# A change to a kernel

A Trainium2 kernel in Tile for eight cores. Each change is traced through the code before it is run; then its result is given, and at the end why.

## The inputs

From the reference program:

~~~python
kernel_name = 'mk_recurrent_d1_jaxref_r8_281d79'
~~~

The reference program's inputs, by name, type and shape, before any split over the cores:

~~~text
L0_attn_x: bfloat16 [16, 256, 128]
L0_attn_Wq: bfloat16 [128, 128]
L0_attn_Aq: bfloat16 [128, 8]
L0_attn_Bq: bfloat16 [8, 128]
L0_attn_Wk: bfloat16 [128, 128]
L0_attn_Ak: bfloat16 [128, 8]
L0_attn_Bk: bfloat16 [8, 128]
L0_attn_Wv: bfloat16 [128, 128]
L0_attn_Av: bfloat16 [128, 8]
L0_attn_Bv: bfloat16 [8, 128]
L0_attn_Wp: bfloat16 [128, 128]
L0_ffn_W1: bfloat16 [8, 128, 512]
L0_ffn_b1: bfloat16 [8, 512]
L0_ffn_W2: bfloat16 [8, 512, 128]
L0_ffn_b2: bfloat16 [8, 128]
L0_ffn_Wr: bfloat16 [128, 8]
L0_ffn_br: bfloat16 [8]
~~~

## The kernel

This version passes the check below.

~~~python
import numpy as np
import ml_dtypes
import concourse.bass as bass
import concourse.tile as tile
from concourse import mybir
from concourse.libnrt import PhysicalAddress, get_dma_mask_from_physical, logical_to_physical_core_id
BF = mybir.dt.bfloat16
F16 = mybir.dt.float16
F32 = mybir.dt.float32
ACTF = mybir.ActivationFunctionType
OP = mybir.AluOpType
AX = mybir.AxisListType
NEG = -1.0e30
MROW = 11
MSC = 64.0
def input_shard_spec():
    return {"L0_attn_x": (("core_a", "core_b", "hbm"), None, None)}
def _bc(ap, axis, n):
    shape = list(ap.shape)
    shape[axis] = n
    return ap.broadcast_to(shape)
def _consts():
    ident = np.eye(128)
    k = np.arange(32)[:, None]
    c = np.arange(32)[None, :]
    u = np.arange(224)[None, :]
    tri1 = np.where((c > k) | (k == 31), NEG, 0.0)
    win1 = np.where(k == 31, u < 96, (u - 96 == k)).astype(np.float64)
    tri2 = np.where((k > c) | (k == 0), NEG, 0.0)
    win2 = np.where(k == 0, u >= 128, (u - 96 == k)).astype(np.float64)
    mc = np.tile(np.concatenate([tri1, tri2, win1, win2], axis=1), (4, 1))
    jt = np.zeros((128, 256))
    for p in range(128):
        if p % 32 in (8, 9, 10):
            jt[p] = np.arange(256)
        if p % 32 == MROW:
            jt[p] = MSC
    start = 2.0 ** (-(2.0 ** (-(4 - 3))))
    slopes = [np.float32(start * start**i) for i in range(16)]
    al = np.zeros((128, 4), np.float32)
    for g in range(4):
        for r in range(4):
            s = np.float32(slopes[4 * g + r])
            for k in range(3):
                part = np.float32(s.astype(ml_dtypes.bfloat16))
                al[32 * r + 8 + k, g] = -part
                s = np.float32(s - part)
    rank = np.tile(8.0 - np.arange(8), (128, 1))
    return (
        np.concatenate([ident, al, rank], axis=1).astype(ml_dtypes.bfloat16),
        np.concatenate([jt, mc], axis=1).astype(ml_dtypes.bfloat16),
    )
def kernel(tc, ins, outs):
    nc = tc.nc
    x_d = ins["L0_attn_x"]
    out = outs[0]
    ca_np, cb_np = _consts()
    ca_d = nc.inline_tensor(ca_np, name="ca")
    cb_d = nc.inline_tensor(cb_np, name="cb")
    with (
        tc.sbuf_pool(name="s", bufs=1) as s,
        tc.sbuf_pool(name="w", bufs=2) as w,
        tc.psum_pool(name="pa", bufs=2) as pa,
        tc.psum_pool(name="pf", bufs=2) as pf,
        tc.psum_pool(name="py", bufs=1) as py,
        tc.psum_pool(name="pm", bufs=1) as pm,
    ):
        x = s.tile([128, 2, 2, 128], BF, name="x")
        ca = s.tile([128, 140], BF, name="ca")
        cb = s.tile([128, 768], BF, name="cb")
        la = s.tile([128, 3, 32], BF, name="la")
        lb = s.tile([128, 128], BF, name="lb")
        wqkv = s.tile([128, 3, 128], BF, name="wqkv")
        wp = s.tile([128, 128], BF, name="wp")
        wr = s.tile([128, 8], BF, name="wr")
        br = s.tile([128, 8], BF, name="br")
        b1 = s.tile([8, 512], BF, name="b1")
        b2 = s.tile([8, 128], BF, name="b2")
        w1 = s.tile([128, 8, 512], BF, name="w1")
        w2 = s.tile([128, 8, 4, 128], BF, name="w2")
        nc.vector.memset(la[:], 0.0)
        nc.sync.dma_start(out=x[:], in_=x_d[:, :, :].rearrange("b (p c) d -> p b c d", c=2))
        nc.scalar.dma_start(out=ca[:], in_=ca_d[:, :])
        for i, n in enumerate("qkv"):
            (nc.sync, nc.sync, nc.scalar)[i].dma_start(out=la[:, i, 0:8], in_=ins["L0_attn_A" + n][:, :])
            nc.gpsimd.dma_start(out=lb[32 * i : 32 * i + 8, :], in_=ins["L0_attn_B" + n][:, :])
        for i, n in enumerate("qkv"):
            (nc.scalar, nc.sync, nc.sync)[i].dma_start(out=wqkv[:, i], in_=ins["L0_attn_W" + n][:, :])
        nc.sync.dma_start(out=wr[:], in_=ins["L0_ffn_Wr"][:, :])
        nc.sync.dma_start(out=cb[:], in_=cb_d[:, :])
        nc.gpsimd.dma_start(out=br[:], in_=_bc(ins["L0_ffn_br"][:].unsqueeze(0), 0, 128))
        nc.sync.dma_start(out=b1[:], in_=ins["L0_ffn_b1"][:, :])
        nc.sync.dma_start(out=wp[:], in_=ins["L0_attn_Wp"][:, :])
        for h in range(2):
            es = slice(4 * h, 4 * h + 4)
            nc.sync.dma_start(out=w1[:, es], in_=ins["L0_ffn_W1"][es].rearrange("e d h -> d e h"))
            nc.sync.dma_start(out=w2[:, es], in_=ins["L0_ffn_W2"][es].rearrange("e (p c) d -> p e c d", c=4))
        nc.sync.dma_start(out=b2[:], in_=ins["L0_ffn_b2"][:, :])
        ident = ca[:, 0:128]
        alb = ca[:, 128:132]
        rank = ca[:, 132:140]
        jt = cb[:, 0:256]
        tri = cb[:, 256:320].rearrange("p (m c) -> p m c", m=2)
        win = cb[:, 320:768].rearrange("p (m u) -> p m u", m=2)
        tiny = s.tile([128, 4], F32, name="tiny")
        mhalf = s.tile([128, 4], F32, name="mhalf")
        wz = s.tile([128, 512], BF, name="wz")
        every = [s.tile([128, 7, 256], BF, name=f"every{b}") for b in range(2)]
        nc.vector.memset(tiny[:], 1.0)
        nc.vector.memset(wz[:], 0.0)
        tiny3 = s.tile([128, 4], F32, name="tiny3")
        nc.scalar.activation(tiny3[:], tiny[:], ACTF.Exp)
        nc.gpsimd.memset(mhalf[:], -0.5)
        psel = s.tile([128, 16, 32], BF, name="psel")
        nc.vector.memset(psel[:], 0.0)
        nc.vector.memset(every[0][:], 0.0)
        nc.vector.memset(every[1][:, 3:7], 0.0)
        nc.gpsimd.memset(every[1][:, 0:3], 0.0)
        ones = s.tile([128, 128], BF, name="ones")
        nc.gpsimd.memset(ones[:], 1.0)
        nc.gpsimd.tensor_copy(psel[:, :, 0:8], ident.rearrange("p (h d) -> p h d", d=8))
        psel = psel[:].rearrange("p h d -> p (h d)")
        nm = [s.tile([128, 128], BF, name=f"nm{i}") for i in range(2)]
        for i in range(2):
            nc.gpsimd.memset(nm[i][:], 0.0)
        v1 = s.tile([128, 4, 16, 9], F16, name="v1")
        pz = py.tile([128, 512], F32, name="pz", tag="y")
        for _ in range(7):
            nc.tensor.matmul(pz[:], wz[:, 0:128], wz[:], start=True, stop=True)
        al = s.tile([128, 4], F32, name="al")
        st = s.tile([128, 4, 6], F32, name="st")
        mv = s.tile([128, 4, 2], F32, name="mv")
        ve = s.tile([128, 4], F32, name="ve")
        rstd = s.tile([128, 4], F32, name="rstd")
        nmr = s.tile([128, 1], F32, name="nmr")
        xn = s.tile([128, 4, 128], F16, name="xn")
        xc = x[:].rearrange("p b c d -> p (b c) d")
        aT = s.tile([96, 128], BF, name="aT")
        xT = s.tile([128, 4, 128], BF, name="xT")
        we = s.tile([128, 3, 128], F16, name="we")
        wqT = s.tile([128, 512], F16, name="wqT")
        wkT = s.tile([128, 512], F16, name="wkT")
        wvT = s.tile([128, 128], F16, name="wvT")
        xnT = s.tile([128, 2, 256], F16, name="xnT")
        xnT2 = xnT[:].rearrange("d b t -> d (b t)")
        wpT = s.tile([128, 128], BF, name="wpT")
        lg = s.tile([128, 5, 8], F32, name="lg")
        lgc = s.tile([128, 4, 8], F32, name="lgc")
        lmx = s.tile([128, 4], F32, name="lmx")
        eqm = s.tile([128, 4, 8], F32, name="eqm")
        idx = s.tile([128, 4], BF, name="idx")
        idxb = s.tile([128, 2, 256], BF, name="idxb")
        b1T = s.tile([128, 4, 8], F32, name="b1T")
        qT = [s.tile([128, 2, 256], F16, name=f"qT{g}") for g in range(4)]
        kT = [s.tile([128, 2, 256], F16, name=f"kT{g}") for g in range(4)]
        with tc.manual_schedule(
            engines={mybir.EngineType.PE, mybir.EngineType.DVE, mybir.EngineType.Activation, mybir.EngineType.Pool}
        ):
            for c in range(4):
                nc.vector.bn_stats(st[:, c], xc[:, c])
            for c in range(4):
                nc.vector.bn_aggr(mv[:, c], st[:, c])
            nc.vector.tensor_scalar(ve[:], mv[:, :, 1], 1e-5, None, OP.add)
            nc.gpsimd.tensor_tensor(rstd[:], ve[:], mhalf[:], OP.pow)
            nc.vector.tensor_copy(al[:], alb)
            paT = pf.tile([96, 128], BF, name="paT", tag="f")
            nc.tensor.transpose(paT[:], la[:].rearrange("p n r -> p (n r)"), ident)
            nc.scalar.activation(aT[:], paT[:], ACTF.Copy, scale=2.0)
            pt = pf.tile([128, 4, 128], BF, name="pt", tag="f")
            for c in range(4):
                nc.tensor.transpose(pt[:, c], xc[:, c], ident)
            nc.scalar.copy(xT[:], pt[:])
            pab = pa.tile([128, 2, 512], F32, name="pab", tag="a")
            pav = pm.tile([128, 128], F32, name="pav", tag="m")
            for i in range(3):
                dst = pab[:, i, 0:128] if i < 2 else pav[:]
                nc.tensor.matmul(dst, aT[32 * i : 32 * i + 8, :], lb[32 * i : 32 * i + 8, :], start=True, stop=True)
            nc.vector.tensor_tensor(we[:, 0:2], pab[:, :, 0:128], wqkv[:, 0:2], OP.add)
            pwq = pf.tile([128, 512], F32, name="pwq", tag="f")
            nc.tensor.matmul(pwq[:], we[:, 0], psel, start=True, stop=True)
            pwk = pf.tile([128, 512], F32, name="pwk", tag="f")
            nc.tensor.matmul(pwk[:], we[:, 1], psel, start=True, stop=True)
            prl = pa.tile([128, 2, 512], F32, name="prl", tag="a")
            rl = prl[:, 0, 0:40].rearrange("p (n e) -> p n e", e=8)
            for c in range(4):
                nc.tensor.matmul(rl[:, c], xT[:, c], wr[:], start=True, stop=True)
            nc.tensor.matmul(rl[:, 4], ones[:], wr[:], start=True, stop=True)
            nc.vector.scalar_tensor_tensor(nmr[:], mv[:, 3:4, 0], -1.0, rstd[:, 3:4], OP.mult, OP.mult)
            nc.scalar.activation(xn[:, 3], xc[:, 3], ACTF.Identity, bias=nmr[:], scale=rstd[:, 3:4])
            for c in range(3):
                nc.vector.tensor_scalar(xn[:, c], xc[:, c], mv[:, c, 0:1], rstd[:, c : c + 1], OP.subtract, OP.mult)
            nc.vector.tensor_tensor(we[:, 2], pav[:], wqkv[:, 2], OP.add)
            ptn0 = py.tile([128, 2, 128], F32, name="ptn0", tag="y")
            ptn1 = pm.tile([128, 2, 128], F32, name="ptn1", tag="m")
            for c in range(2):
                nc.tensor.matmul(ptn0[:, c], xn[:, c], ident, start=True, stop=True)
            nc.tensor.matmul(ptn1[:, 1], xn[:, 3], ident, start=True, stop=True)
            nc.tensor.matmul(ptn1[:, 0], xn[:, 2], ident, start=True, stop=True)
            nc.scalar.activation(wqT[:], pwq[:], ACTF.Copy, scale=1.0 / np.sqrt(8.0))
            nc.vector.tensor_copy(wkT[:], pwk[:])
            nc.scalar.copy(xnT[:, 0].rearrange("d (p c) -> d p c", c=2), ptn0[:].rearrange("d c p -> d p c"))
            nc.vector.tensor_copy(xnT[:, 1].rearrange("d (p c) -> d p c", c=2), ptn1[:].rearrange("d c p -> d p c"))
            nc.scalar.copy(lg[:], rl)
            nc.gpsimd.tensor_tensor(lgc[:], _bc(mv[:, :, 0:1], 2, 8), _bc(lg[:, 4:5], 1, 4), OP.mult)
            nc.gpsimd.tensor_tensor(lgc[:], lg[:, 0:4], lgc[:], OP.subtract)
            nc.gpsimd.tensor_tensor(lgc[:], lgc[:], _bc(rstd[:].unsqueeze(2), 2, 8), OP.mult)
            nc.gpsimd.tensor_tensor(lgc[:], lgc[:], _bc(br[:].unsqueeze(1), 1, 4), OP.add)
            nc.gpsimd.memset(v1[:], 1.0)
            def qk(g):
                pool, tag = ((pf, "f"), (pf, "f")) if g % 2 == 0 else ((py, "y"), (pm, "m")), None
                (p0, t0), (p1, t1) = pool
                pq = p0.tile([128, 512], F32, name="pq", tag=t0)
                pk = p1.tile([128, 512], F32, name="pk", tag=t1)
                nc.tensor.matmul(pq[:], wqT[:, g * 128 : g * 128 + 128], xnT2, start=True, stop=True)
                nc.tensor.matmul(pk[:], wkT[:, g * 128 : g * 128 + 128], xnT2, start=True, stop=True)
                nc.scalar.activation(
                    qT[g][:].rearrange("p b t -> p (b t)"), pq[:], ACTF.Identity, bias=al[:, g : g + 1]
                )
                nc.vector.tensor_tensor(
                    kT[g][:], pk[:].rearrange("p (b t) -> p b t", b=2), _bc(jt.unsqueeze(1), 1, 2), OP.add
                )
            qk(0)
            nc.vector.tensor_reduce(lmx[:], lgc[:], axis=AX.X, op=OP.max)
            nc.vector.tensor_tensor(eqm[:], lgc[:], _bc(lmx[:].unsqueeze(2), 2, 8), OP.is_equal)
            nc.gpsimd.tensor_tensor(eqm[:], eqm[:], _bc(rank.unsqueeze(1), 1, 4), OP.mult)
            qk(1)
            nc.vector.tensor_reduce(idx[:], eqm[:], axis=AX.X, op=OP.max)
            pwv = pa.tile([128, 2, 512], F32, name="pwv", tag="a")
            nc.tensor.matmul(pwv[:, 0, 0:128], we[:, 2], ident, start=True, stop=True)
            b1v = b1[:].rearrange("e (p c) -> e p c", c=4)
            for c in range(4):
                nc.tensor.matmul(pwv[:, 1, 8 * c : 8 * c + 8], b1v[:, :, c], ident[0:8, 0:8], start=True, stop=True)
            pwp = pwv[:, 1, 64:128].bitcast(BF)
            nc.tensor.transpose(pwp, wp[:], ident)
            nc.scalar.activation(wpT[:], pwp, ACTF.Copy, scale=0.5)
            nc.scalar.copy(wvT[:], pwv[:, 0, 0:128])
            nc.scalar.copy(b1T[:].rearrange("p c e -> p (c e)"), pwv[:, 1, 0:32])
            pidx = pf.tile([128, 2, 2, 128], F32, name="pidx", tag="f")
            for c in range(4):
                nc.tensor.matmul(
                    pidx[:, c // 2, c % 2], _bc(idx[:, c : c + 1], 1, 128), ident, start=True, stop=True
                )
            nc.scalar.copy(
                idxb[:].rearrange("d b (p c) -> d b c p", c=2), pidx[:]
            )
        xm = s.tile([128, 8, 512], BF, name="xm")
        idxb2 = idxb[:].rearrange("d b t -> d (b t)")
        def ffn_mask(e):
            mk = w.tile([128, 512], BF, name="mk", bufs=4)
            nc.vector.tensor_scalar(mk[:], idxb2, float(8 - e), None, OP.is_equal)
            nc.gpsimd.tensor_tensor(xm[:, e], mk[:], xnT2, OP.mult)
        def vproj():
            ps = pf.tile([128, 4, 128], F32, name="pv", tag="f")
            for c in range(4):
                nc.tensor.matmul(ps[:, c], xnT2[:, c * 128 : c * 128 + 128], wvT[:], start=True, stop=True)
            nc.scalar.copy(v1[:, :, :, 0:8], ps[:].rearrange("p c (h d) -> p c h d", d=8))
        yacc = {}
        hq = []
        def ffn_up(n, act):
            e, c = divmod(n, 4)
            w1v = w1[:, e].rearrange("d (p c) -> d p c", c=4)
            ps = pf.tile([128, 512], F32, name="ph", tag="f")
            nc.tensor.matmul(ps[:], w1v[:, :, c], xm[:, e], start=True, stop=True)
            h = w.tile([128, 512], BF, name="h", bufs=4)
            if act:
                nc.scalar.activation(h[:], ps[:], ACTF.Relu, bias=b1T[:, c, e : e + 1])
            else:
                nc.vector.tensor_scalar(h[:], ps[:], b1T[:, c, e : e + 1], 0.0, OP.add, OP.max)
            hq.append((e, c, h))
        def ffn_down():
            e, c, h = hq.pop(0)
            if "y" not in yacc:
                yacc["y"] = py.tile([128, 512], F32, name="yT", tag="y")
            yT = yacc["y"]
            nc.tensor.matmul(yT[:], w2[:, e, c], h[:], start=(e == 0 and c == 0), stop=False)
            if e == 7 and c == 3:
                ob = _bc(ones[0:8, 0:1], 1, 512)
                nc.tensor.matmul(yT[:], b2[:], ob, start=False, stop=True)
        mx = [s.tile([128, 4, 4, 3], F32, name=f"mx{b}") for b in range(2)]
        def rows(n):
            b, g, rr = n // 8, (n // 2) % 4, n % 2
            return b, g, rr
        def masks(S, k, r, m):
            rg = slice(32 * r, 32 * r + 32)
            for blk in range(4):
                dg = S[:, k].rearrange("p (n c) -> p n c", c=128)[:, 0:4:2, 32 * blk : 32 * blk + 32]
                yield dg, win[rg, m, 96 - 32 * blk : 224 - 32 * blk], _bc(tri[rg, m : m + 1], 1, 2)
        def s1(n):
            b, g, rr = rows(n)
            S = pa.tile([128, 2, 512], F32, name="S", tag="a")
            ops = []
            for k in range(2):
                r = 2 * rr + k
                q = qT[g][32 * r : 32 * r + MROW, b]
                kk = kT[g][32 * r : 32 * r + MROW, b]
                ops.append([
                    (S[:, k, 128:384], q[:, 128:256], kk[:, 0:256]),
                    (S[:, k, 0:128], q[:, 0:128], kk[:, 0:128]),
                    *masks(S, k, r, 0),
                ])
            return S, ops
        def emit(lists):
            for t, step in enumerate(zip(*lists)):
                for dst, lh, rh in step:
                    nc.tensor.matmul(dst, lh, rh, start=t == 0, stop=t == len(lists[0]) - 1, skip_group_check=True)
        def rowmax(n, S):
            b, g, rr = rows(n)
            nc.vector.tensor_reduce(
                mx[b][:, g, 2 * rr : 2 * rr + 2, :],
                S[:, :, 0:384].rearrange("p k (n c) -> p k n c", c=128),
                axis=AX.X,
                op=OP.max,
            )
        def fold(n):
            b, g, rr = rows(n)
            m = mx[b][:, g, 2 * rr : 2 * rr + 2]
            t = nm[n % 2]
            nc.vector.tensor_copy(t[:, 0:2], m[:, :, 0])
            nc.vector.tensor_tensor(t[:, 2:4], m[:, :, 1], m[:, :, 2], OP.max)
        mts = {}
        NDMA = 13
        sel4 = s.tile([128, 4], F16, name="sel4")
        nc.gpsimd.tensor_scalar(sel4[:], ident[:, 0:4], MSC, None, OP.mult)
        def fold_b(n):
            b, g, rr = rows(n)
            if "m" not in yacc:
                yacc["m"] = pm.tile([128, 512], F32, name="mall", tag="m")
            ps = yacc["m"][:, 384:448].bitcast(BF)
            nc.tensor.transpose(ps, nm[n % 2][:], ident)
            mt = w.tile([128, 128], F16, name="mT", bufs=4)
            nc.scalar.activation(mt[:], ps, ACTF.Copy, scale=-1.0 / MSC)
            if n < NDMA:
                p0 = 64 * rr + MROW
                for q in range(2):
                    nc.sync.dma_start(
                        out=qT[g][p0 : p0 + 33 : 32, b, 128 * q : 128 * q + 128], in_=mt[2 * q : 2 * q + 2, :]
                    )
            else:
                mts[n] = mt
        o = s.tile([128, 2, 2, 128], BF, name="o")
        oT = s.tile([128, 2, 256], BF, name="oT")
        pend = {}
        po = {}
        def s2(n):
            b, g, rr = rows(n)
            S = pa.tile([128, 2, 512], F32, name="S", tag="a")
            hi = MROW + 1 if n < NDMA else MROW
            ops = []
            for k in range(2):
                r = 2 * rr + k
                q = qT[g][32 * r : 32 * r + hi, b]
                kk = kT[g][32 * r : 32 * r + hi, b]
                ops.append([
                    (S[:, k, 0:256], kk[:, 0:128], q[:, 0:256]),
                    (S[:, k, 256:384], kk[:, 128:256], q[:, 128:256]),
                    *masks(S, k, r, 1),
                ])
            return S, ops
        def submax(n, S):
            if n >= NDMA:
                for k in range(2):
                    for blk in range(3):
                        c = k if blk == 0 else 2 + k
                        nc.tensor.matmul(
                            S[:, k, 128 * blk : 128 * blk + 128],
                            _bc(sel4[:, c : c + 1], 1, 128),
                            mts[n][:],
                            start=False,
                            stop=False,
                            skip_group_check=True,
                        )
        def probs(n, S):
            P = w.tile([128, 2, 384], F16, name="P", bufs=3)
            nc.scalar.activation(P[:], S[:, :, 0:384], ACTF.Exp)
            pend[n] = P
        def pv(n):
            b, g, rr = rows(n)
            P = pend.pop(n)
            if n % 8 == 0:
                po[b] = yacc["m"][:, 0:288].rearrange("p (q h d) -> p q h d", q=2, h=16)
            p = po[b]
            for k in range(2):
                hh = 4 * g + 2 * rr + k
                nc.tensor.matmul(p[:, 0, hh], P[:, k, 0:128], v1[:, 2 * b, hh], start=True, stop=True, skip_group_check=True)
                nc.tensor.matmul(p[:, 1, hh], P[:, k, 128:256], v1[:, 2 * b, hh], start=True, stop=False, skip_group_check=True)
                nc.tensor.matmul(p[:, 1, hh], P[:, k, 256:384], v1[:, 2 * b + 1, hh], start=False, stop=True, skip_group_check=True)
        def norm(b, h0, h1):
            p = po[b][:, :, h0:h1]
            rc = w.tile([128, 2, 16], F32, name="rc")
            r = rc[:, :, 0 : h1 - h0]
            nc.vector.reciprocal(r, p[:, :, :, 8])
            nc.vector.tensor_tensor(
                o[:, b].rearrange("p q (h d) -> p q h d", d=8)[:, :, h0:h1],
                p[:, :, :, 0:8],
                _bc(r.unsqueeze(3), 3, 8),
                OP.mult,
            )
        def norm_b(b):
            pt = pf.tile([128, 2, 128], BF, name="poT", tag="f")
            for qb in range(2):
                nc.tensor.transpose(pt[:, qb], o[:, b, qb], ident)
            nc.vector.tensor_copy(oT[:, b], pt[:].rearrange("d q t -> d (q t)"))
        th = s.tile([128, 512], F32, name="th")
        gT = s.tile([128, 2, 256], BF, name="gT")
        gt = s.tile([128, 2, 2, 128], BF, name="gt")
        def gate():
            yT = yacc["y"]
            nc.scalar.activation(th[:], yT[:], ACTF.Tanh, scale=0.5)
            nc.vector.scalar_tensor_tensor(gT[:].rearrange("d b t -> d (b t)"), th[:], 1.0, yT[:], OP.add, OP.mult)
        def gate_b():
            pt = pf.tile([128, 2, 2, 128], BF, name="pgt", tag="f")
            for b in range(2):
                gv = gT[:, b].rearrange("d (p c) -> d p c", c=2)
                for c in range(2):
                    nc.tensor.transpose(pt[:, b, c], gv[:, :, c], ident)
            nc.vector.tensor_copy(gt[:], pt[:])
        res = s.tile([128, 2, 2, 128], BF, name="res")
        def final(b):
            ps = pf.tile([128, 2, 128], F32, name="pao", tag="f")
            ov = oT[:, b].rearrange("d (p c) -> d p c", c=2)
            for c in range(2):
                nc.tensor.matmul(ps[:, c], ov[:, :, c], wpT[:], start=True, stop=True)
            t = w.tile([128, 2, 128], BF, name="t")
            nc.vector.tensor_tensor(t[:], ps[:], gt[:, b], OP.mult)
            nc.vector.tensor_tensor(res[:, b], t[:], x[:, b], OP.add)
        def send(cc, b):
            for arm in tc.SwitchCoreId([mybir.EngineType.Pool], n=256):
                base = arm.logical - arm.logical % 8
                rank_ = arm.logical % 8
                phys0 = logical_to_physical_core_id(base, arm.node_id_4) % 128
                if rank_ == 0:
                    inc = 0
                    for r in range(1, 8):
                        ph = logical_to_physical_core_id(base + r, arm.node_id_4) % 128
                        inc += bin(get_dma_mask_from_physical(ph, phys0)).count("1")
                    if b == 0:
                        cc.wait_entry_barrier(synchronizes=[e[:] for e in every])
                    cc.wait_inc(cc.sems[b], inc, acquire=[every[b][:]])
                else:
                    me = int(arm) % 128
                    pa0 = PhysicalAddress.from_phys(phys0)
                    cc.remote_dma(
                        every[b][:, rank_ - 1],
                        res[:, b].rearrange("p c d -> p (c d)"),
                        remote_sem=cc.sems[b],
                        pid=pa0.pnc,
                        routing_id=pa0.rid,
                        dma_engine_mask=get_dma_mask_from_physical(me, phys0),
                    )
        SK = 3
        N = 16
        st_ = {"f": 0}
        def up(*acts):
            for act in acts:
                if st_["f"] < 32:
                    ffn_up(st_["f"], act)
                    st_["f"] += 1
        def down(keep):
            while len(hq) > keep:
                ffn_down()
        with tc.collective(replica_groups=[list(range(8))], shared_outs=[e[:] for e in every], sems=2) as cc:
            with tc.manual_schedule(engines={mybir.EngineType.PE, mybir.EngineType.DVE, mybir.EngineType.Activation, mybir.EngineType.Pool}):
                for i in range(N):
                    j = i - SK
                    if i == 1:
                        pz = pa.tile([128, 2, 512], F32, name="pz2", tag="a")
                        for _ in range(4):
                            nc.tensor.matmul(pz[:, 0], wz[:, 0:128], wz[:], start=True, stop=True)
                    Sa, ops = s1(i)
                    Sb = None
                    if j >= 0:
                        Sb, ops2 = s2(j)
                        ops = ops + ops2
                    emit(ops)
                    if i >= 1:
                        fold_b(i - 1)
                    rowmax(i, Sa)
                    fold(i)
                    if j >= 0:
                        probs(j, Sb)
                    if i == 0:
                        ffn_mask(0)
                        qk(2)
                        qk(3)
                        ffn_mask(1)
                    if i == 1:
                        vproj()
                    if 1 <= i < 4:
                        ffn_mask(2 * i)
                        ffn_mask(2 * i + 1)
                    if 2 <= i < 7:
                        up(True)
                        down(1)
                    else:
                        down(0)
                    if j - 1 >= 0:
                        pv(j - 1)
                        if j - 1 == 7:
                            norm(0, 0, 16)
                        if j - 1 == 8:
                            norm_b(0)
                    if 2 <= i < 7:
                        up(False, True)
                    elif i >= 1:
                        up(True, False)
                down(0)
                gate()
                S13, ops = s2(13)
                emit(ops)
                submax(13, S13)
                probs(13, S13)
                fold_b(15)
                S14, ops = s2(14)
                emit(ops)
                submax(14, S14)
                probs(14, S14)
                pv(12)
                pv(13)
                norm(1, 0, 12)
                gate_b()
                S15, ops = s2(15)
                emit(ops)
                submax(15, S15)
                probs(15, S15)
                final(0)
                pv(14)
                pv(15)
                norm(1, 12, 16)
                norm_b(1)
                final(1)
            for b in range(2):
                send(cc, b)
        orow = out[:, :, :].rearrange("b (p c) d -> p b (c d)", c=2)
        nc.sync.dma_start(out=orow[:, 0:1], in_=res[:, 0:1].rearrange("p b c d -> p b (c d)"))
        nc.sync.dma_start(out=orow[:, 2:16:2], in_=every[0][:])
        nc.scalar.dma_start(out=orow[:, 1:2], in_=res[:, 1:2].rearrange("p b c d -> p b (c d)"))
        nc.scalar.dma_start(out=orow[:, 3:9:2], in_=every[1][:, 0:3])
        nc.sync.dma_start(out=orow[:, 9:16:2], in_=every[1][:, 3:7])
~~~

## The check

Each version is built for the chip and then run in the instruction-level simulator with its race detector on. The run must end, and the outputs must be finite and agree with the reference within bounds. A version can fail by a data race, a semaphore race, a deadlock, NaN or inf, wrong values, a read of memory that it has not written, or a refusal by the build. The simulator fills memory that was never written with NaN and refuses most reads of bytes that still belong to an earlier tile. Tile gives a tile its slot at its first write; tiles of one tag take their slots in the order in which the code first writes them, while other ready work may be reordered; a deadlock over slots is found when the kernel is built. The race detector takes semaphore waits and drains, with what follows from them, as order. Queue order serves between TensorE's matmuls and transposes, except in the row-tile case below; on another engine it does not order a compute instruction's write after an earlier compute instruction's read, whatever the distance. It also counts as data races, when nothing orders them, two engines on one PSUM bank and 32-partition quadrant, reads included; two matmuls from different row tiles of one tiling mode into one bank and quadrant; and two Pool instructions in which different Q7 cores both read or both write the same 16 partitions, the cores being counted from each operand's start partition. A wait on an engine's compute instruction covers its earlier compute instructions. Most reads of SBUF or PSUM bytes last written under another tensor's name are refused, padding included.

## Change 1, to the kernel above

~~~diff
--- before.py
+++ after.py
@@ -13,6 +13,7 @@
 NEG = -1.0e30
 MROW = 11
 MSC = 64.0
+CAP = 128
 def input_shard_spec():
     return {"L0_attn_x": (("core_a", "core_b", "hbm"), None, None)}
 def _bc(ap, axis, n):
@@ -46,36 +47,48 @@
                 al[32 * r + 8 + k, g] = -part
                 s = np.float32(s - part)
     rank = np.tile(8.0 - np.arange(8), (128, 1))
+    base = np.tile(float(CAP) * np.arange(8), (128, 1))
+    before = np.arange(128)[:, None] < np.arange(128)[None, :]
+    p = np.arange(128)[:, None]
+    slot = np.concatenate([p + CAP * np.arange(8), CAP * p, CAP * p + CAP], axis=1)
     return (
-        np.concatenate([ident, al, rank], axis=1).astype(ml_dtypes.bfloat16),
-        np.concatenate([jt, mc], axis=1).astype(ml_dtypes.bfloat16),
+        np.concatenate([ident, al, rank, base], axis=1).astype(ml_dtypes.bfloat16),
+        np.concatenate([jt, mc, before], axis=1).astype(ml_dtypes.bfloat16),
+        np.arange(8 * CAP)[None, :].astype(np.float16),
+        slot.astype(np.float32),
     )
 def kernel(tc, ins, outs):
     nc = tc.nc
     x_d = ins["L0_attn_x"]
     out = outs[0]
-    ca_np, cb_np = _consts()
+    ca_np, cb_np, ci_np, cs_np = _consts()
     ca_d = nc.inline_tensor(ca_np, name="ca")
     cb_d = nc.inline_tensor(cb_np, name="cb")
+    ci_d = nc.inline_tensor(ci_np, name="ci")
+    cs_d = nc.inline_tensor(cs_np, name="cs")
     with (
         tc.sbuf_pool(name="s", bufs=1) as s,
         tc.sbuf_pool(name="w", bufs=2) as w,
         tc.psum_pool(name="pa", bufs=2) as pa,
-        tc.psum_pool(name="pf", bufs=2) as pf,
+        tc.psum_pool(name="pf", bufs=1) as pf,
+        tc.psum_pool(name="pg", bufs=1) as pg,
         tc.psum_pool(name="py", bufs=1) as py,
         tc.psum_pool(name="pm", bufs=1) as pm,
     ):
         x = s.tile([128, 2, 2, 128], BF, name="x")
-        ca = s.tile([128, 140], BF, name="ca")
-        cb = s.tile([128, 768], BF, name="cb")
+        ca = s.tile([128, 148], BF, name="ca")
+        cb = s.tile([128, 896], BF, name="cb")
+        ci = s.tile([128, 8 * CAP], F16, name="ci")
+        cs = s.tile([128, 10], F32, name="cs")
         la = s.tile([128, 3, 32], BF, name="la")
         lb = s.tile([128, 128], BF, name="lb")
         wqkv = s.tile([128, 3, 128], BF, name="wqkv")
         wp = s.tile([128, 128], BF, name="wp")
         wr = s.tile([128, 8], BF, name="wr")
         br = s.tile([128, 8], BF, name="br")
-        b1 = s.tile([8, 512], BF, name="b1")
-        b2 = s.tile([8, 128], BF, name="b2")
+        b1 = s.tile([128, 512], BF, name="b1")
+        cst = s.tile([128, 128], BF, name="cst")
+        nots = s.tile([128, 512], F16, name="nots")
         w1 = s.tile([128, 8, 512], BF, name="w1")
         w2 = s.tile([128, 8, 4, 128], BF, name="w2")
         nc.vector.memset(la[:], 0.0)
@@ -88,17 +101,19 @@
             (nc.scalar, nc.sync, nc.sync)[i].dma_start(out=wqkv[:, i], in_=ins["L0_attn_W" + n][:, :])
         nc.sync.dma_start(out=wr[:], in_=ins["L0_ffn_Wr"][:, :])
         nc.sync.dma_start(out=cb[:], in_=cb_d[:, :])
-        nc.gpsimd.dma_start(out=br[:], in_=_bc(ins["L0_ffn_br"][:].unsqueeze(0), 0, 128))
-        nc.sync.dma_start(out=b1[:], in_=ins["L0_ffn_b1"][:, :])
+        nc.sync.dma_start(out=br[:], in_=_bc(ins["L0_ffn_br"][:].unsqueeze(0), 0, 128))
+        nc.sync.dma_start(out=ci[:], in_=_bc(ci_d[:, :], 0, 128))
+        nc.sync.dma_start(out=cs[:], in_=cs_d[:, :])
         nc.sync.dma_start(out=wp[:], in_=ins["L0_attn_Wp"][:, :])
         for h in range(2):
             es = slice(4 * h, 4 * h + 4)
             nc.sync.dma_start(out=w1[:, es], in_=ins["L0_ffn_W1"][es].rearrange("e d h -> d e h"))
             nc.sync.dma_start(out=w2[:, es], in_=ins["L0_ffn_W2"][es].rearrange("e (p c) d -> p e c d", c=4))
-        nc.sync.dma_start(out=b2[:], in_=ins["L0_ffn_b2"][:, :])
         ident = ca[:, 0:128]
         alb = ca[:, 128:132]
         rank = ca[:, 132:140]
+        base = ca[:, 140:148]
+        before = cb[:, 768:896]
         jt = cb[:, 0:256]
         tri = cb[:, 256:320].rearrange("p (m c) -> p m c", m=2)
         win = cb[:, 320:768].rearrange("p (m u) -> p m u", m=2)
@@ -121,8 +136,6 @@
         nc.gpsimd.tensor_copy(psel[:, :, 0:8], ident.rearrange("p (h d) -> p h d", d=8))
         psel = psel[:].rearrange("p h d -> p (h d)")
         nm = [s.tile([128, 128], BF, name=f"nm{i}") for i in range(2)]
-        for i in range(2):
-            nc.gpsimd.memset(nm[i][:], 0.0)
         v1 = s.tile([128, 4, 16, 9], F16, name="v1")
         pz = py.tile([128, 512], F32, name="pz", tag="y")
         for _ in range(7):
@@ -149,8 +162,12 @@
         lmx = s.tile([128, 4], F32, name="lmx")
         eqm = s.tile([128, 4, 8], F32, name="eqm")
         idx = s.tile([128, 4], BF, name="idx")
-        idxb = s.tile([128, 2, 256], BF, name="idxb")
-        b1T = s.tile([128, 4, 8], F32, name="b1T")
+        oh = s.tile([128, 4, 8], BF, name="oh")
+        pc = s.tile([128, 4, 8], F32, name="pc")
+        sid = s.tile([128, 4], F32, name="sid")
+        sidh = s.tile([128, 4], F16, name="sidh")
+        sidb = s.tile([128, 512], F16, name="sidb")
+        flag = s.tile([128, 1], mybir.dt.int32, name="flag")
         qT = [s.tile([128, 2, 256], F16, name=f"qT{g}") for g in range(4)]
         kT = [s.tile([128, 2, 256], F16, name=f"kT{g}") for g in range(4)]
         with tc.manual_schedule(
@@ -166,7 +183,7 @@
             paT = pf.tile([96, 128], BF, name="paT", tag="f")
             nc.tensor.transpose(paT[:], la[:].rearrange("p n r -> p (n r)"), ident)
             nc.scalar.activation(aT[:], paT[:], ACTF.Copy, scale=2.0)
-            pt = pf.tile([128, 4, 128], BF, name="pt", tag="f")
+            pt = pg.tile([128, 4, 128], BF, name="pt", tag="g")
             for c in range(4):
                 nc.tensor.transpose(pt[:, c], xc[:, c], ident)
             nc.scalar.copy(xT[:], pt[:])
@@ -178,7 +195,7 @@
             nc.vector.tensor_tensor(we[:, 0:2], pab[:, :, 0:128], wqkv[:, 0:2], OP.add)
             pwq = pf.tile([128, 512], F32, name="pwq", tag="f")
             nc.tensor.matmul(pwq[:], we[:, 0], psel, start=True, stop=True)
-            pwk = pf.tile([128, 512], F32, name="pwk", tag="f")
+            pwk = pg.tile([128, 512], F32, name="pwk", tag="g")
             nc.tensor.matmul(pwk[:], we[:, 1], psel, start=True, stop=True)
             prl = pa.tile([128, 2, 512], F32, name="prl", tag="a")
             rl = prl[:, 0, 0:40].rearrange("p (n e) -> p n e", e=8)
@@ -206,76 +223,135 @@
             nc.gpsimd.tensor_tensor(lgc[:], lgc[:], _bc(rstd[:].unsqueeze(2), 2, 8), OP.mult)
             nc.gpsimd.tensor_tensor(lgc[:], lgc[:], _bc(br[:].unsqueeze(1), 1, 4), OP.add)
             nc.gpsimd.memset(v1[:], 1.0)
-            def qk(g):
-                pool, tag = ((pf, "f"), (pf, "f")) if g % 2 == 0 else ((py, "y"), (pm, "m")), None
-                (p0, t0), (p1, t1) = pool
-                pq = p0.tile([128, 512], F32, name="pq", tag=t0)
-                pk = p1.tile([128, 512], F32, name="pk", tag=t1)
+            for i in range(2):
+                nc.gpsimd.memset(nm[i][:], 0.0)
+            nc.gpsimd.memset(b1[:], 0.0)
+            nc.gpsimd.memset(cst[:], 0.0)
+            nc.gpsimd.memset(nots[:], 1.0)
+            def qk(g, bq, bk):
+                pq = bq[0].tile([128, 512], F32, name="pq", tag=bq[1])
+                pk = bk[0].tile([128, 512], F32, name="pk", tag=bk[1])
                 nc.tensor.matmul(pq[:], wqT[:, g * 128 : g * 128 + 128], xnT2, start=True, stop=True)
                 nc.tensor.matmul(pk[:], wkT[:, g * 128 : g * 128 + 128], xnT2, start=True, stop=True)
                 nc.scalar.activation(
                     qT[g][:].rearrange("p b t -> p (b t)"), pq[:], ACTF.Identity, bias=al[:, g : g + 1]
                 )
+                return pk
+            def kadd(g, pk):
                 nc.vector.tensor_tensor(
                     kT[g][:], pk[:].rearrange("p (b t) -> p b t", b=2), _bc(jt.unsqueeze(1), 1, 2), OP.add
                 )
-            qk(0)
+            rankb = _bc(rank.unsqueeze(1), 1, 4)
+            kadd(0, qk(0, (pf, "f"), (pg, "g")))
             nc.vector.tensor_reduce(lmx[:], lgc[:], axis=AX.X, op=OP.max)
             nc.vector.tensor_tensor(eqm[:], lgc[:], _bc(lmx[:].unsqueeze(2), 2, 8), OP.is_equal)
-            nc.gpsimd.tensor_tensor(eqm[:], eqm[:], _bc(rank.unsqueeze(1), 1, 4), OP.mult)
-            qk(1)
+            nc.vector.tensor_tensor(eqm[:], eqm[:], rankb, OP.mult)
             nc.vector.tensor_reduce(idx[:], eqm[:], axis=AX.X, op=OP.max)
+            nc.vector.tensor_tensor(oh[:], rankb, _bc(idx[:].unsqueeze(2), 2, 8), OP.is_equal)
+            pk1 = qk(1, (py, "y"), (pm, "m"))
             pwv = pa.tile([128, 2, 512], F32, name="pwv", tag="a")
             nc.tensor.matmul(pwv[:, 0, 0:128], we[:, 2], ident, start=True, stop=True)
-            b1v = b1[:].rearrange("e (p c) -> e p c", c=4)
-            for c in range(4):
-                nc.tensor.matmul(pwv[:, 1, 8 * c : 8 * c + 8], b1v[:, :, c], ident[0:8, 0:8], start=True, stop=True)
             pwp = pwv[:, 1, 64:128].bitcast(BF)
             nc.tensor.transpose(pwp, wp[:], ident)
+            nc.scalar.copy(wvT[:], pwv[:, 0, 0:128])
             nc.scalar.activation(wpT[:], pwp, ACTF.Copy, scale=0.5)
-            nc.scalar.copy(wvT[:], pwv[:, 0, 0:128])
-            nc.scalar.copy(b1T[:].rearrange("p c e -> p (c e)"), pwv[:, 1, 0:32])
-            pidx = pf.tile([128, 2, 2, 128], F32, name="pidx", tag="f")
+        nc.sync.dma_start(out=b1[0:8], in_=ins["L0_ffn_b1"][:, :])
+        nc.sync.dma_start(out=cst[32:40], in_=ins["L0_ffn_b2"][:, :])
+        sel = s.tile([128, 4, 8 * CAP], F16, name="sel")
+        selT = s.tile([128, 8, 512], F16, name="selT")
+        xg = s.tile([128, 8 * CAP], F16, name="xg")
+        Y = s.tile([128, 8, 128], BF, name="Y")
+        yacc = {}
+        b1v = b1[:].rearrange("e (p c) -> e p c", c=4)
+        def positions():
+            pp = pf.tile([128, 5, 8], F32, name="pp", tag="f")
+            nc.tensor.matmul(pp[:, 0:4], before, oh[:], start=True, stop=False, skip_group_check=True)
+            for k in range(1, 5):
+                nc.tensor.matmul(pp[:, k:5], ones[:], oh[:, 0 : 5 - k], start=False, stop=k == 4, skip_group_check=True)
+            return pp
+        def slots(pp):
+            nc.vector.scalar_tensor_tensor(
+                pc[:], pp[:, 0:4], CAP - 1.0, _bc(base.unsqueeze(1), 1, 4), OP.min, OP.add
+            )
+            nc.vector.tensor_reduce(flag[:], pp[:, 4], axis=AX.X, op=OP.max)
+            nc.vector.tensor_tensor(pc[:], pc[:], oh[:], OP.mult)
+            nc.vector.tensor_reduce(sid[:], pc[:], axis=AX.X, op=OP.add)
+            nc.vector.tensor_copy(sidh[:], sid[:])
+        def bcast_slots():
+            ps = pf.tile([128, 2, 2, 128], F32, name="psid", tag="f")
             for c in range(4):
                 nc.tensor.matmul(
-                    pidx[:, c // 2, c % 2], _bc(idx[:, c : c + 1], 1, 128), ident, start=True, stop=True
+                    ps[:, c // 2, c % 2], _bc(sidh[:, c : c + 1], 1, 128), ident, start=True, stop=True
                 )
-            nc.scalar.copy(
-                idxb[:].rearrange("d b (p c) -> d b c p", c=2), pidx[:]
-            )
-        xm = s.tile([128, 8, 512], BF, name="xm")
-        idxb2 = idxb[:].rearrange("d b t -> d (b t)")
-        def ffn_mask(e):
-            mk = w.tile([128, 512], BF, name="mk", bufs=4)
-            nc.vector.tensor_scalar(mk[:], idxb2, float(8 - e), None, OP.is_equal)
-            nc.gpsimd.tensor_tensor(xm[:, e], mk[:], xnT2, OP.mult)
+            nc.scalar.copy(sidb[:].rearrange("d (b p c) -> d b c p", b=2, c=2), ps[:])
         def vproj():
-            ps = pf.tile([128, 4, 128], F32, name="pv", tag="f")
+            ps = pg.tile([128, 4, 128], F32, name="pv", tag="g")
             for c in range(4):
                 nc.tensor.matmul(ps[:, c], xnT2[:, c * 128 : c * 128 + 128], wvT[:], start=True, stop=True)
             nc.scalar.copy(v1[:, :, :, 0:8], ps[:].rearrange("p c (h d) -> p c h d", d=8))
-        yacc = {}
-        hq = []
-        def ffn_up(n, act):
-            e, c = divmod(n, 4)
+        def select(c):
+            nc.vector.tensor_scalar(sel[:, c], ci[:], sid[:, c : c + 1], None, OP.is_equal)
+        def selectT(eng, e):
+            eng.tensor_scalar(selT[:, e], sidb[:], cs[:, e : e + 1], None, OP.is_equal)
+        def absent():
+            lt = w.tile([8, 512], F16, name="lt", bufs=1)
+            nc.vector.tensor_scalar(lt[:], sidb[0:8], cs[0:8, 8:9], None, OP.is_lt)
+            nc.vector.scalar_tensor_tensor(nots[0:8], sidb[0:8], cs[0:8, 9:10], lt[:], OP.is_ge, OP.add)
+        def gather(h):
+            ps = (pf, pg)[h].tile([128, 512], F32, name="pxg", tag="fg"[h])
+            cols = slice(512 * h, 512 * h + 512)
+            for c in range(4):
+                nc.tensor.matmul(ps[:], xn[:, c], sel[:, c, cols], start=c == 0, stop=c == 3)
+            if h == 0:
+                nc.scalar.copy(xg[:, cols], ps[:])
+            else:
+                nc.vector.tensor_copy(xg[:, cols], ps[:])
+        hs = {}
+        def up(e, act):
+            ps = pf.tile([128, 4, 128], F32, name="ph", tag="f")
             w1v = w1[:, e].rearrange("d (p c) -> d p c", c=4)
-            ps = pf.tile([128, 512], F32, name="ph", tag="f")
-            nc.tensor.matmul(ps[:], w1v[:, :, c], xm[:, e], start=True, stop=True)
-            h = w.tile([128, 512], BF, name="h", bufs=4)
+            for c in range(4):
+                nc.tensor.matmul(ps[:, c], w1v[:, :, c], xg[:, CAP * e : CAP * e + CAP], start=True, stop=False)
+                nc.tensor.matmul(ps[:, c], b1v[:, :, c], _bc(ident[:, e : e + 1], 1, CAP), start=False, stop=True)
+            h = w.tile([128, 4, 128], BF, name="h", bufs=3)
             if act:
-                nc.scalar.activation(h[:], ps[:], ACTF.Relu, bias=b1T[:, c, e : e + 1])
+                nc.scalar.activation(h[:], ps[:], ACTF.Relu)
             else:
-                nc.vector.tensor_scalar(h[:], ps[:], b1T[:, c, e : e + 1], 0.0, OP.add, OP.max)
-            hq.append((e, c, h))
-        def ffn_down():
-            e, c, h = hq.pop(0)
-            if "y" not in yacc:
+                nc.vector.tensor_scalar(h[:], ps[:], 0.0, None, OP.max)
+            hs[e] = h
+        def down(e):
+            q, i = divmod(e, 4)
+            if i == 0:
+                yacc["g"] = pg.tile([128, 4, 128], F32, name="pY", tag="g")
+            ps = yacc["g"]
+            for c in range(4):
+                nc.tensor.matmul(ps[:, i], hs[e][:, c], w2[:, e, c], start=c == 0, stop=c == 3)
+            if i == 3:
+                nc.vector.tensor_copy(Y[:, 4 * q : 4 * q + 4], ps[:])
+                nc.sync.dma_start(out=cst[4 * q : 4 * q + 4], in_=Y[CAP - 1 : CAP, 4 * q : 4 * q + 4])
+        def unsort(e):
+            if e == 0:
                 yacc["y"] = py.tile([128, 512], F32, name="yT", tag="y")
+            nc.tensor.matmul(yacc["y"][:], Y[:, e], selT[:, e], start=e == 0, stop=False)
+        def consts():
+            nc.tensor.matmul(yacc["y"][:], cst[:], nots[:], start=False, stop=True)
+        def dense():
             yT = yacc["y"]
-            nc.tensor.matmul(yT[:], w2[:, e, c], h[:], start=(e == 0 and c == 0), stop=False)
-            if e == 7 and c == 3:
-                ob = _bc(ones[0:8, 0:1], 1, 512)
-                nc.tensor.matmul(yT[:], b2[:], ob, start=False, stop=True)
+            for e in range(8):
+                ge = w.tile([128, 512], F16, name="ge", bufs=1)
+                xm = w.tile([128, 512], F16, name="xm", bufs=1)
+                nc.vector.tensor_scalar(ge[:], sidb[:], float(CAP * e), None, OP.is_ge)
+                nc.vector.scalar_tensor_tensor(ge[:], sidb[:], CAP * (e + 1.0), ge[:], OP.is_lt, OP.mult)
+                nc.vector.tensor_tensor(xm[:], ge[:], xnT2, OP.mult)
+                w1v = w1[:, e].rearrange("d (p c) -> d p c", c=4)
+                for c in range(4):
+                    ps = pf.tile([128, 512], F32, name="phd", tag="f")
+                    nc.tensor.matmul(ps[:], w1v[:, :, c], xm[:], start=True, stop=False)
+                    nc.tensor.matmul(ps[:], b1v[:, :, c], _bc(ident[:, e : e + 1], 1, 512), start=False, stop=True)
+                    h = w.tile([128, 512], BF, name="hd", bufs=2)
+                    nc.scalar.activation(h[:], ps[:], ACTF.Relu)
+                    nc.tensor.matmul(yT[:], w2[:, e, c], h[:], start=(e == 0 and c == 0), stop=False)
+            nc.tensor.matmul(yT[:], cst[32:40], _bc(ones[32:40, 0:1], 1, 512), start=False, stop=True)
         mx = [s.tile([128, 4, 4, 3], F32, name=f"mx{b}") for b in range(2)]
         def rows(n):
             b, g, rr = n // 8, (n // 2) % 4, n % 2
@@ -396,7 +472,7 @@
                 OP.mult,
             )
         def norm_b(b):
-            pt = pf.tile([128, 2, 128], BF, name="poT", tag="f")
+            pt = pg.tile([128, 2, 128], BF, name="poT", tag="g")
             for qb in range(2):
                 nc.tensor.transpose(pt[:, qb], o[:, b, qb], ident)
             nc.vector.tensor_copy(oT[:, b], pt[:].rearrange("d q t -> d (q t)"))
@@ -449,17 +525,9 @@
                     )
         SK = 3
         N = 16
-        st_ = {"f": 0}
-        def up(*acts):
-            for act in acts:
-                if st_["f"] < 32:
-                    ffn_up(st_["f"], act)
-                    st_["f"] += 1
-        def down(keep):
-            while len(hq) > keep:
-                ffn_down()
+        ENG = {mybir.EngineType.PE, mybir.EngineType.DVE, mybir.EngineType.Activation, mybir.EngineType.Pool}
         with tc.collective(replica_groups=[list(range(8))], shared_outs=[e[:] for e in every], sems=2) as cc:
-            with tc.manual_schedule(engines={mybir.EngineType.PE, mybir.EngineType.DVE, mybir.EngineType.Activation, mybir.EngineType.Pool}):
+            with tc.manual_schedule(engines=ENG):
                 for i in range(N):
                     j = i - SK
                     if i == 1:
@@ -479,31 +547,47 @@
                     if j >= 0:
                         probs(j, Sb)
                     if i == 0:
-                        ffn_mask(0)
-                        qk(2)
-                        qk(3)
-                        ffn_mask(1)
+                        pp = positions()
+                        kadd(1, pk1)
+                        slots(pp)
                     if i == 1:
+                        bcast_slots()
                         vproj()
-                    if 1 <= i < 4:
-                        ffn_mask(2 * i)
-                        ffn_mask(2 * i + 1)
-                    if 2 <= i < 7:
-                        up(True)
-                        down(1)
-                    else:
-                        down(0)
+                        select(0)
+                        select(1)
+                    if i == 2:
+                        kadd(2, qk(2, (py, "y"), (pg, "g")))
+                        select(2)
+                        for e in range(8):
+                            selectT(nc.gpsimd, e)
+                    if i == 3:
+                        select(3)
+                        absent()
+                    if i == 4:
+                        kadd(3, qk(3, (py, "y"), (pg, "g")))
+                        gather(0)
+                    if i == 5:
+                        gather(1)
+                    if 6 <= i < 14:
+                        up(i - 6, True)
+                    if i == 8:
+                        over = nc.values_load(flag[0:1, 0:1])
                     if j - 1 >= 0:
                         pv(j - 1)
                         if j - 1 == 7:
                             norm(0, 0, 16)
                         if j - 1 == 8:
                             norm_b(0)
-                    if 2 <= i < 7:
-                        up(False, True)
-                    elif i >= 1:
-                        up(True, False)
-                down(0)
+                    if 7 <= i < 15:
+                        down(i - 7)
+                    if 11 <= i < 15:
+                        unsort(i - 11)
+                for e in range(4, 8):
+                    unsort(e)
+                consts()
+            with tc.If(over >= CAP):
+                dense()
+            with tc.manual_schedule(engines=ENG):
                 gate()
                 S13, ops = s2(13)
                 emit(ops)
~~~

### Trace

1. Hunks in order.
 - Constants: `CAP = 128`; `base` and `before` are appended to `ca` (148 columns) and `cb` (896 columns); new `ci` [1,1024] F16 and `cs` [128,10] F32.
 - Pools: `pf` goes from two buffers to one; a new `pg` has one, tag "g".
 - Tiles: `b1` grows to 128 rows, `b2` is replaced by `cst`, and `nots` is new. The `br` DMA moves to sync.
 - Memsets: `nm` moves later on Pool; `b1`, `cst` and `nots` get memsets.
 - Router: `pt` and `pwk` move to `pg`; `qk` is split from `kadd`; `oh`, `pc`, `sid`, `sidh`, `sidb` and `flag` are new.
 - FFN: the masked FFN becomes gather, `up`, `down`, `unsort`, `consts`, plus `dense` under `tc.If`.
 - `norm_b` takes its tile from `pg`, tag "g".
 - Loop: a new placement of these calls by `i`.

2. PSUM space. `pa` holds two tiles of 4 KiB, which is 4 banks. `pf`, `pg`, `py` and `pm` hold one bank each, which makes 8 of 8. It fits exactly, but every tag other than "a" now has a single slot.

3. Do the positions come out right? `nc.tensor.matmul(pp[:, 0:4], before, oh[:], start=True, ...)` counts earlier partitions of the same chunk. For k=1, `pp[:, 1:5]` takes `oh[:, 0:4]`; for k=4, `pp[:, 4:5]` takes `oh[:, 0:1]`. The shapes agree. Column 4 is not written by the first matmul, but the Trainium skill's PSUM page says the first matmul clears the written bits of the whole bank, so k=1 overwrites there and k=2..4 add. `pp[:, 4]` becomes the total per expert.

4. Slot values. `pc` is min(pos,127)+128e, masked by `oh` and summed, so `sid` is at most 1023 and exact in F16. If every count is at most 127, positions end at 126 and slot 127 of each expert stays empty. Its `Y` row is then relu(b1)·W2, which is the constant for absent tokens. `over >= CAP` catches the rest. The arithmetic holds.

5. Layout of `sidb`. The copy writes "d (b p c) -> d b c p" from chunks (b c), the same token order as `xnT`. `selT` compares with p+128e. `absent` gives (s >= 128e+128) + (s < 128e) on rows 0:8; `cst` rows 0:8 and 32:40 are filled by DMA and the other rows are zero from the memset. Every row that `consts` contracts has been written.

6. `cst[4q:4q+4]` is [4,128] while its source `Y[127:128, 4q:4q+4]` is [1,4,128]. The element counts agree at 512 and each side takes its partitions from dim 0. The Trainium skill does not say whether the builder wants equal shapes, so the point stays open and no verdict rests on it.

7. New operands. The Pool `tensor_scalar` reads SBUF only (`sidb`, `cs`). `slots` has one PSUM input, `pp`, and `base` is in SBUF. The matmuls mix BF16 and F16, with no fp32 operand. `sidh` is written by `tensor_copy` before `bcast_slots` reads it. These are legal.

8. Tag "f" through the loop, with one slot.
 - `pq` (0) is drained by its activation.
 - `pp` (i=0) is drained by `slots`.
 - `psid` (i=1) is drained by `sidb`.
 - `pxg` half 0 (i=4) is drained by the copy to `xg`.
 - `ph` (i=6..13) is drained within each `up`.
 - In each case the last reader is emitted before the next first write and needs nothing later.

9. Tags "y" and "m".
 - `pk1` sits in `pm`; `kadd(1, pk1)` comes at i=0 and `mall` is first written by `fold_b(0)` at i=1.
 - `py` serves `pq` at i=2 and i=4, then `yT` from `unsort(0)` at i=11, which lives to `gate`.
 - Nothing else asks for "y" after i=11. `kadd(2)` at i=2 precedes `s1(4)`, and `kadd(3)` at i=4 precedes `s1(6)`. No cycle arises here.

10. Tag "g", with one slot, traced by hand.
 - i=1: `pv`, drained by the copy to `v1`.
 - i=2 and i=4: `pk`, drained by `kadd`.
 - i=5: `pxg` half 1, drained by the DVE copy.
 - i=7: `down(0)`, q=0, i=0, makes `pY`. `down(1..3)` at i=8,9,10 write it, and at i=10 `nc.vector.tensor_copy(Y[:, 4 * q : 4 * q + 4], ps[:])` drains it.
 - i=11: `down(4)` makes the second `pY`, which `down(5)`, `down(6)` and `down(7)` write at i=12,13,14. Its only reader is the copy after `down(7)` at i=14.
 - Does any other "g" tile fall inside i=11..14? `if j - 1 == 8: norm_b(0)` has j=i-3, so j-1=8 at i=12.

11. At i=12 the code emits `pv(8)`, then `norm_b(0)`, then `down(5)`. `norm_b` runs `pt = pg.tile([128, 2, 128], BF, name="poT", tag="g")`, and its first transpose is the first write of `poT`. The tag has one buffer, held by the second `pY`. A slot's release depends on all accessors of the tile, so `poT` needs `down(5)`, `down(6)`, `down(7)` and the copy of `Y[:, 4:8]` to finish.

12. Could PE run those `down` matmuls ahead of the transpose? The loop stands in `with tc.manual_schedule(engines=ENG)`, and `ENG` includes PE, DVE, Activation and Pool. Their order there is the written one, with the transposes of `norm_b(0)` before `down(5)` on the PE queue. The transpose waits for a slot whose release needs `down(5)`, which sits behind it on that queue. That is a cycle, and no data value enters it.

13. Does an escape exist through `oT`? `oT[:, 0]` is read only by `final(0)` after the loop, so the work could have been placed elsewhere, but the printed placement is i=12. In the kernel before the change `poT` came from `pf` with two buffers, and each `ph` was drained at once, so nothing was held across it. The later "g" uses come after the copy at i=14: `norm_b(1)` follows the loop.

14. Remaining places. `dense` reuses tag "f" with `phd`, drained in each pass, and writes the live `yT`; its first matmul has `start` true, so it overwrites. `flag` is written by `slots` at i=0 and loaded at i=8. The memsets of `b1` and `cst` precede their DMAs in the code. No earlier fault is seen.

15. Weighing. The open shape question in step 6 would be a refusal while the code is traced, but nothing printed shows it. The slot cycle of steps 10 to 12 holds on every schedule that keeps PE order. Forecast: the build is expected to find a deadlock over the single "g" slot, `poT` waiting on the second `pY` at i=12.

Verdict before the run: it deadlocks (chance of passing: 6 in 100).

### Result

The version deadlocked.

~~~text
concourse.bass_interp.DeadlockException: Deadlock detected!
Tile poT_978 (needed by I-979, InstMatmult from kernel.py::477) is waiting for a slot of tag 'g' of pool 'pg' (bufs=1); all of that tag's slots are held by pY_918.
If the tiles on a line above must be live at the same time, raise bufs= for their tag or give some of them another tag.
Core 0, ins I-980, InstMatmult from kernel.py::477 deadlocked waiting for instruction I-979, InstMatmult from kernel.py::477 to start in instruction I-980
Core 0, ins I-981, InstTensorCopy from kernel.py::478 deadlocked waiting for instruction I-980, InstMatmult from kernel.py::477 to complete in instruction I-981
Core 0, ins I-981, InstTensorCopy from kernel.py::478 deadlocked waiting for instruction I-979, InstMatmult from kernel.py::477 to complete in instruction I-981
Core 0, ins I-982, InstMatmult from kernel.py::328 deadlocked waiting for instruction I-980, InstMatmult from kernel.py::477 to start in instruction I-982
Core 0, ins I-983, InstMatmult from kernel.py::328 deadlocked waiting for instruction I-982, InstMatmult from kernel.py::328 to start in instruction I-983
Core 0, ins I-984, InstMatmult from kernel.py::328 deadlocked waiting for instruction I-983, InstMatmult from kernel.py::328 to start in instruction I-984
Core 0, ins I-986, InstMatmult from kernel.py::335 deadlocked waiting for instruction I-985, InstMatmult from kernel.py::328 to start in instruction I-986
Core 0, ins I-989, InstMatmult from kernel.py::381 deadlocked waiting for instruction I-986, InstMatmult from kernel.py::335 to start in instruction I-989
Core 0, ins I-990, InstMatmult from kernel.py::381 deadlocked waiting for instruction I-989, InstMatmult from concourse/kernel
~~~

## Trying a fix

Steps 11 and 12 found this fault: the message's poT_978, needed by I-979, waits for the only slot of tag 'g', held by pY_918, while I-982, likely the first matmul of `down(5)`, waits behind I-980. `poT` needs a slot whose tiles are drained at once: tag "f".

~~~diff
--- before.py
+++ after.py
@@ -473,5 +473,5 @@
             )
         def norm_b(b):
-            pt = pg.tile([128, 2, 128], BF, name="poT", tag="g")
+            pt = pf.tile([128, 2, 128], BF, name="poT", tag="f")
             for qb in range(2):
                 nc.tensor.transpose(pt[:, qb], o[:, b, qb], ident)
~~~

At i=12 `up(6)` and its Relu stand before `norm_b(0)`, so the "f" slot comes free without any `down`; the copy to `oT` frees it before `up(7)`. After the loop `pgt`, `pao` and `poT` follow one another, each drained at once. PSUM stays at 8 banks. The risk is a second fault that the deadlock hid, in `dense` under `tc.If`, the `flag` load or the numerics; none shows in the printed lines. Chance of passing: 77 in 100.

The patched version passed the check.

The run confirms that the build finds an order and that the simulated outputs agree; it was not run on a chip, and it does not show whether `dense` ran. The patch cures the fault. `poT` now shares one slot with `ph`, so the `ph` of `up(7)` waits for the copy to `oT`. "without any `down`" is too strong: the Relu's `h` reuses a slot last read by the earlier `down(3)`. Moving `norm_b(0)` to i=15 is another place, untested.

## Why change 1 failed

The deciding rule is that a slot is released only after every access to its tile. With one buffer, a new tile's first write therefore cannot stand ahead of the old tile's remaining writes on a queue whose order is fixed. It follows from Tile's release of slots and from the written order that `tc.manual_schedule` keeps. Before the change, `poT` came from `pf` with two buffers, and no tile held across iterations shared that tag.

On a chip. The build stops while the instructions are being ordered, so no program exists and nothing reaches a chip.

The trace in hindsight. The forecast was right. Steps 10 to 12 decided it, and they hold. Step 8 recounts tag "f" correctly, and the patched version rests on it. The doubt of step 6, the [4,128] destination against a [1,4,128] source, is settled for this check: the patched version keeps the line and passes.

To carry over. When a tag has one buffer and a tile of it is written or read over several iterations, list every other first write of that tag between its creation and its last access. In a manually ordered block, one such write placed on a queue before a remaining access to the held tile, or before work which that access needs, closes a cycle.
